# A change to a kernel

A Trainium2 kernel in Tile for eight cores. Each change is traced through the code before it is run; then its result is given, and at the end why.

## The inputs

From the reference program:

~~~python
kernel_name = 'mk_prb_d1_jaxref_r8_989fe9'
_drawn_inputs = setup_float32
def setup_float32(seed: int=0):
    np.random.seed(seed)
    _w = jnp.asarray
    def _L0_attn_setup():
        import jax, jax.numpy as jnp
        import numpy as np
        H = 16
        TOPK_RATIO = 0.05
        LN_EPS = 1e-05
        def _layernorm(t, gamma, beta):
            mu = t.mean(-1, keepdims=True)
            var = t.var(-1, keepdims=True)
            return (t - mu) * jax.lax.rsqrt(var + LN_EPS) * gamma + beta
        key = jax.random.key(0)
        ks = jax.random.split(key, 4)
        B, N, C = (2, 256, 128)
        x = jax.random.normal(ks[0], (B, N, C), dtype=jnp.float32)
        Wqkv = jax.random.normal(ks[1], (3 * C, C), dtype=jnp.float32) * (1.0 / np.sqrt(C))
        Wproj = jax.random.normal(ks[2], (C, C), dtype=jnp.float32) * (1.0 / np.sqrt(C))
        return {'x': x, 'Wqkv': Wqkv, 'bqkv': jnp.zeros((3 * C,), jnp.float32), 'q_gamma': jnp.ones((C // H,), jnp.float32), 'q_beta': jnp.zeros((C // H,), jnp.float32), 'k_gamma': jnp.ones((C // H,), jnp.float32), 'k_beta': jnp.zeros((C // H,), jnp.float32), 'alpha': jnp.full((H,), 0.5, jnp.float32), 'Wproj': Wproj, 'bproj': jnp.zeros((C,), jnp.float32)}
    _L0_attn_in = _L0_attn_setup()
    def _L0_ffn_setup():
        import jax, jax.numpy as jnp
        import numpy as np
        NUM_OPS, B, T, D = (8, 8, 64, 128)
        key = jax.random.key(0)
        k1, k2, k3, k4 = jax.random.split(key, 4)
        x = jax.random.normal(k1, (B, T, D), dtype=jnp.float32)
        W = jax.random.normal(k2, (NUM_OPS, D, D), dtype=jnp.float32) * 0.02
        b = jnp.zeros((NUM_OPS, D), dtype=jnp.float32)
        logits = 0.001 * jax.random.normal(k3, (NUM_OPS,), dtype=jnp.float32)
        u = jax.random.uniform(k4, (NUM_OPS,), dtype=jnp.float32, minval=1e-06, maxval=1.0 - 1e-06)
        return {'x': x, 'W': W, 'b': b, 'logits': logits, 'u': u}
    _L0_ffn_in = _L0_ffn_setup()
    _d = {'L0_attn_x': _L0_attn_in['x'], 'L0_attn_Wqkv': _L0_attn_in['Wqkv'], 'L0_attn_bqkv': _L0_attn_in['bqkv'], 'L0_attn_q_gamma': _L0_attn_in['q_gamma'], 'L0_attn_q_beta': _L0_attn_in['q_beta'], 'L0_attn_k_gamma': _L0_attn_in['k_gamma'], 'L0_attn_k_beta': _L0_attn_in['k_beta'], 'L0_attn_alpha': _L0_attn_in['alpha'], 'L0_attn_Wproj': _L0_attn_in['Wproj'], 'L0_attn_bproj': _L0_attn_in['bproj'], 'L0_ffn_W': _L0_ffn_in['W'], 'L0_ffn_b': _L0_ffn_in['b'], 'L0_ffn_logits': _L0_ffn_in['logits'], 'L0_ffn_u': _L0_ffn_in['u']}
    _x0 = _d['L0_attn_x']
    _d['L0_attn_x'] = jax.random.normal(jax.random.fold_in(jax.random.key(0), 1), (32, 256, 128), dtype=_x0.dtype)
    del _x0
    return _d
def setup_float32(seed=0):
    import zlib
    import numpy as np
    out = dict(_drawn_inputs(seed))
    spreads = {'L0_attn_bqkv': (0.0, 0.1),
     'L0_attn_q_gamma': (1.0, 0.2),
     'L0_attn_q_beta': (0.0, 0.1),
     'L0_attn_k_gamma': (1.0, 0.2),
     'L0_attn_k_beta': (0.0, 0.8),
     'L0_attn_alpha': (0.5, 0.6),
     'L0_attn_bproj': (0.0, 0.1),
     'L0_ffn_b': (0.0, 0.1)}
    factors = {}
    for name, (base, spread) in spreads.items():
        noise = np.random.default_rng([zlib.crc32(name.encode()), seed]).standard_normal(out[name].shape)
        drawn = base * np.exp(spread * noise) if base else spread * noise
        out[name] = jnp.asarray(drawn.astype(out[name].dtype))
    for name, factor in factors.items():
        out[name] = (out[name] * factor).astype(out[name].dtype)
    return out
def setup_inputs():
    return {k: jnp.asarray(v).astype(jnp.bfloat16) for k, v in setup_float32(0).items()}
~~~

## The kernel

This version passes the check below.

~~~python
import numpy as np
import ml_dtypes
import concourse.bass as bass
from concourse import mybir
F32, F16, BF16, F32R = mybir.dt.float32, mybir.dt.float16, mybir.dt.bfloat16, mybir.dt.float32r
ALU = mybir.AluOpType
AF = mybir.ActivationFunctionType
AX = mybir.AxisListType
NB = 4
SCALE = 1.0 / float(np.sqrt(8.0))
EPS = 1e-5
def input_shard_spec():
    return {"L0_attn_x": (("core_a", "core_b", "hbm"), None, None)}
def kernel(tc, ins, outs):
    nc = tc.nc
    V, A, G, T, S = nc.vector, nc.scalar, nc.gpsimd, nc.tensor, nc.sync
    x, out = ins["L0_attn_x"], outs[0]
    blk = (np.arange(128)[:, None] // 8 == np.arange(128)[None, :] // 8).astype(np.float32)
    eye = np.eye(128, dtype=np.float32)
    sel = np.zeros((128, 4, 128), np.float32)
    for g in range(4):
        for j in range(4):
            for d in range(8):
                sel[32 * g + 8 * j + d, j, 32 * g + d] = 1.0
    one_rows = np.zeros((128, 1), np.float32)
    for g in range(4):
        one_rows[32 * g + 8:32 * g + 11] = 1.0
    c16 = nc.inline_tensor(np.concatenate([eye, eye - blk / 8, blk], 1).astype(np.float16), name="c16")
    cs16 = nc.inline_tensor(sel.reshape(128, 512).astype(np.float16), name="cs16")
    c32 = nc.inline_tensor(np.concatenate([one_rows, np.tile(np.arange(8, dtype=np.float32), (128, 1))], 1), name="c32")
    pad = np.zeros((128, 3, 4, 32), np.float32)
    for j in range(4):
        for a, val in enumerate((1.0, 2e-8, 1e-8)):
            pad[:, a, j, 8 * j:8 * j + 8] = val
    cbf = nc.inline_tensor(pad.reshape(128, 384).astype(ml_dtypes.bfloat16), name="cbf")
    with (
        tc.sbuf_pool(name="const", bufs=1) as cp,
        tc.sbuf_pool(name="batch", bufs=2) as bp,
        tc.sbuf_pool(name="work", bufs=4) as wp,
        tc.psum_pool(name="ps", bufs=1) as pp,
    ):
        xts = [cp.tile([128, 2, 128], BF16, name=f"xt{b}") for b in range(NB)]
        S.dma_start(out=xts[0][:], in_=x[0].rearrange("(p t) c -> p t c", t=2))
        wq = cp.tile([128, 3, 128], BF16, name="wq")
        A.dma_start(out=wq[:], in_=ins["L0_attn_Wqkv"].rearrange("(s o) c -> o s c", s=3))
        k16 = cp.tile([128, 3, 128], F16, name="k16")
        S.dma_start(out=k16[:], in_=c16[:, :].rearrange("p (a b) -> p a b", a=3))
        ident, cmat, bmask = k16[:, 0, :], k16[:, 1, :], k16[:, 2, :]
        A.preload_act_table_set("natural_log_exp_and_others")
        rw = cp.tile([1, 640], BF16, name="rw")
        off, o = {}, 0
        for nm in ("L0_attn_bqkv", "L0_attn_q_gamma", "L0_attn_k_gamma", "L0_attn_q_beta", "L0_attn_k_beta",
                   "L0_attn_alpha", "L0_attn_bproj", "L0_ffn_logits", "L0_ffn_u"):
            n = ins[nm].shape[0]
            off[nm] = (o, n)
            o += n
        def row(nm, lo=0, n=None):
            a, m = off[nm]
            return rw[0:1, a + lo:a + lo + (m if n is None else n)]
        def load_row(eng, nm):
            eng.dma_start(out=row(nm), in_=ins[nm][:].unsqueeze(0))
        load_row(S, "L0_attn_bqkv")
        bavg = cp.tile([128, 128], F32R, name="bavg")
        A.activation(bavg[:], bmask, AF.Copy, scale=0.125)
        kc32 = cp.tile([128, 9], F32, name="kc32")
        for nm in ("L0_attn_k_gamma", "L0_attn_k_beta", "L0_attn_q_gamma", "L0_attn_q_beta"):
            load_row(S, nm)
        S.dma_start(out=kc32[:], in_=c32[:, :])
        onerow, iota = kc32[:, 0:1], kc32[:, 1:9]
        ksel = cp.tile([128, 4, 128], F16, name="ksel")
        S.dma_start(out=ksel[:], in_=cs16[:, :].rearrange("p (j c) -> p j c", j=4))
        S.dma_start(out=xts[1][:], in_=x[1].rearrange("(p t) c -> p t c", t=2))
        wp_ = cp.tile([128, 128], BF16, name="wp_")
        S.dma_start(out=wp_[:], in_=ins["L0_attn_Wproj"][:, :])
        load_row(S, "L0_attn_alpha")
        onesp = cp.tile([128, 3, 4, 32], BF16, name="onesp")
        S.dma_start(out=onesp[:], in_=cbf[:, :].rearrange("p (a j c) -> p a j c", a=3, j=4))
        for nm in ("L0_ffn_logits", "L0_ffn_u", "L0_attn_bproj"):
            load_row(S, nm)
        wb = cp.tile([128, 8, 128], BF16, name="wb")
        S.dma_start(out=wb[:], in_=ins["L0_ffn_W"].rearrange("n d e -> d n e"))
        fb = cp.tile([8, 128], BF16, name="fb")
        S.dma_start(out=fb[:], in_=ins["L0_ffn_b"][:, :])
        for b in range(2, NB):
            S.dma_start(out=xts[b][:], in_=x[b].rearrange("(p t) c -> p t c", t=2))
        epst = cp.tile([128, 1], F32, name="epst")
        V.memset(epst[:], EPS)
        ones = cp.tile([1, 128], BF16, name="ones")
        V.memset(ones[:], 1.0)
        KP = [cp.tile([128, 4, 256], F16, name=f"KP{b}") for b in range(NB)]
        QP = [cp.tile([128, 4, 256], F16, name=f"QP{b}") for b in range(NB)]
        QTM = [cp.tile([128, 2, 4, 4, 32], F16, name=f"QTM{b}") for b in range(2)]
        VP = [cp.tile([128, 2, 16, 32], BF16, name=f"VP{b}") for b in range(2)]
        VS = [cp.tile([128, 2, 132], BF16, name=f"VS{b}") for b in range(2)]
        for b in range(2):
            G.memset(QTM[b][:], 0.0)
            G.memset(VP[b][:], 0.0)
            G.memset(VS[b][:], 1.0)
        pw = pp.tile([128, 512], F32, name="pw", tag="st", bufs=2)
        T.matmul(pw[:, 0:128], lhsT=wq[:, 0, :], rhs=cmat, start=True, stop=True)
        T.matmul(pw[:, 128:256], lhsT=wq[:, 1, :], rhs=cmat, start=True, stop=True)
        T.matmul(pw[:, 256:384], lhsT=wq[:, 2, :], rhs=ident, start=True, stop=True)
        pc = pp.tile([128, 16], F32, name="pc", tag="st", bufs=2)
        for i in range(2):
            T.matmul(pc[:, i:i + 1], lhsT=row("L0_attn_bqkv", 128 * i, 128), rhs=ones[0:1, 0:1], start=True, stop=True)
        wqk = cp.tile([128, 256], F16, name="wqk")
        A.copy(out=wqk[:], in_=pw[:, 0:256])
        bqk = cp.tile([128, 2], BF16, name="bqk")
        A.copy(out=bqk[:], in_=pc[:, 0:2])
        T.matmul(pc[:, 8:10], lhsT=cmat, rhs=bqk[:], start=True, stop=True)
        bqc = cp.tile([128, 2], F32, name="bqc")
        wv = cp.tile([128, 128], BF16, name="wv")
        gb = cp.tile([128, 4], F32, name="gb")
        def more_consts():
            A.copy(out=bqc[:], in_=pc[:, 8:10])
            rx = cp.tile([1, 4, 16, 8], BF16, name="rx")
            V.tensor_copy(rx[:], row("L0_attn_q_gamma", 0, 32).rearrange("p (i d) -> p i d", i=4).unsqueeze(2).to_broadcast([1, 4, 16, 8]))
            for i in range(4):
                T.matmul(pc[:, 2 + i:3 + i], lhsT=rx[0:1, i].rearrange("p a d -> p (a d)"), rhs=ones[0:1, 0:1], start=True, stop=True)
            V.tensor_copy(gb[:], pc[:, 2:6])
            A.copy(out=wv[:], in_=pw[:, 256:384])
        late = {}
        def late_consts():
            pw2 = pp.tile([128, 512], F32, name="ms", tag="ms", bufs=2)
            T.matmul(pw2[:, 0:128], lhsT=wp_[:], rhs=ident, start=True, stop=True)
            wpt = cp.tile([128, 128], BF16, name="wpt")
            A.copy(out=wpt[:], in_=pw2[:, 0:128])
            yield
            al = cp.tile([128, 6], F32, name="al")
            pa = pp.tile([128, 32], F32, name="pa", tag="ms", bufs=2)
            ax = cp.tile([1, 16, 8], BF16, name="ax")
            G.tensor_copy(ax[:], row("L0_attn_alpha").unsqueeze(2).to_broadcast([1, 16, 8]))
            T.matmul(pa[:, 0:1], lhsT=ax[:].rearrange("p a d -> p (a d)"), rhs=ones[0:1, 0:1], start=True, stop=True)
            T.matmul(pa[:, 8:16], lhsT=ones[:], rhs=row("L0_ffn_logits"), start=True, stop=True)
            T.matmul(pa[:, 16:24], lhsT=ones[:], rhs=row("L0_ffn_u"), start=True, stop=True)
            lu = cp.tile([128, 2, 8], F32, name="lu")
            A.copy(out=lu[:].rearrange("p a b -> p (a b)"), in_=pa[:, 8:24])
            alb = cp.tile([128, 1], F32, name="alb")
            A.copy(out=alb[:], in_=pa[:, 0:1])
            A.activation(al[:, 0:1], alb[:], AF.Abs)
            A.activation(al[:, 1:2], al[:, 0:1], AF.Exp, scale=-1.0)
            A.activation(al[:, 2:3], alb[:], AF.Sign)
            yield
            V.tensor_scalar(al[:, 1:2], al[:, 1:2], 1.0, None, op0=ALU.add)
            V.reciprocal(al[:, 3:4], al[:, 1:2])
            V.tensor_scalar(al[:, 3:4], al[:, 3:4], -0.5, None, op0=ALU.add)
            V.tensor_tensor(al[:, 3:4], al[:, 3:4], al[:, 2:3], op=ALU.mult)
            V.tensor_scalar(al[:, 4:5], al[:, 3:4], 0.5, None, op0=ALU.add)
            V.tensor_scalar(al[:, 5:6], al[:, 3:4], -1.0, 0.5, op0=ALU.mult, op1=ALU.add)
            late.update(wpt=wpt, a=al[:, 4:5], na=al[:, 5:6])
            yield
            lm = cp.tile([128, 8], F32, name="lm")
            V.max(out=lm[:], in_=lu[:, 0, :])
            el = cp.tile([128, 8], F32, name="el")
            A.activation(el[:], lu[:, 0, :], AF.Exp, bias=lm[:, 0:1], scale=-1.0)
            lnu = cp.tile([128, 8], F32, name="lnu")
            A.activation(lnu[:], lu[:, 1, :], AF.Ln)
            yield
            sc = cp.tile([128, 8], F32, name="sc")
            V.tensor_tensor(sc[:], el[:], lnu[:], op=ALU.mult)
            sm = cp.tile([128, 8], F32, name="sm")
            V.max(out=sm[:], in_=sc[:])
            si = cp.tile([128, 8], mybir.dt.uint32, name="si")
            V.max_index(out=si[:], in_max=sm[:], in_values=sc[:])
            sif = cp.tile([128, 1], F32, name="sif")
            V.tensor_copy(sif[:], si[:, 0:1])
            oh = cp.tile([128, 8], F32, name="oh")
            V.tensor_scalar(oh[:], iota, sif[:], None, op0=ALU.is_equal)
            oh16 = cp.tile([128, 8], F16, name="oh16")
            V.tensor_scalar(oh16[:], iota, sif[:], None, op0=ALU.is_equal)
            yield
            po = pp.tile([8, 128], F16, name="po", tag="ms", bufs=2)
            T.transpose(po[:], oh16[:], ident)
            ohT = cp.tile([8, 128], BF16, name="ohT")
            A.copy(out=ohT[:], in_=po[:])
            wsel = cp.tile([128, 128], F32, name="wsel")
            wtmp = cp.tile([128, 128], F32, name="wtmp")
            G.tensor_scalar(wsel[:], wb[:, 0, :], oh[:, 0:1], 1.0, op0=ALU.mult, op1=ALU.mult)
            for i in range(1, 8):
                yield
                G.tensor_scalar(wtmp[:], wb[:, i, :], oh[:, i:i + 1], 1.0, op0=ALU.mult, op1=ALU.mult)
                G.tensor_tensor(wsel[:], wsel[:], wtmp[:], op=ALU.add)
            wf = cp.tile([128, 128], BF16, name="wf")
            G.tensor_copy(wf[:], wsel[:])
            late.update(wf=wf, ohT=ohT)
        st = {}
        every = [cp.tile([128, 8, 256], BF16, name=f"every{b}") for b in range(NB)]
        def prologue(b):
            s = st[b] = {}
            xt = xts[b]
            E0 = b == 0
            bs = bp.tile([128, 2, 6], F32, name="bs")
            mv = bp.tile([128, 2, 2], F32, name="mv")
            for t in range(2):
                V.bn_stats(out=bs[:, t, :], in_=xt[:, t, :])
            for t in range(2):
                V.bn_aggr(out=mv[:, t, :], in_=bs[:, t, :])
            yield
            rs = bp.tile([128, 2], F32, name="rs")
            A.activation(rs[:], mv[:, :, 1], AF.Ln, bias=epst[:])
            A.activation(rs[:], rs[:], AF.Exp, scale=-0.5)
            yield
            nm = bp.tile([128, 2], F32, name="nm")
            V.scalar_tensor_tensor(nm[:], mv[:, :, 0], -1.0, rs[:], op0=ALU.mult, op1=ALU.mult)
            xn = bp.tile([128, 2, 128], F16, name="xn")
            for t in range(2):
                V.tensor_scalar(xn[:, t, :], xt[:, t, :], rs[:, t:t + 1], nm[:, t:t + 1], op0=ALU.mult, op1=ALU.add)
            yield
            pt = pp.tile([128, 2, 128], F16, name="pt", tag="ms", bufs=2)
            xnT = s["xnT"] = bp.tile([128, 256], F16, name="xnT", bufs=4)
            for t in range(2):
                T.transpose(pt[:, t, :], xn[:, t, :], ident)
            A.copy(out=xnT[:], in_=pt[:])
            yield
            pq = pp.tile([128, 2, 256], F32, name="pq", tag="ms", bufs=2)
            sq = bp.tile([128, 2, 256], F32R, name="sq")
            for i in (1, 0):
                T.matmul(pq[:, i, :], lhsT=wqk[:, 128 * i:128 * i + 128], rhs=xnT[:], start=True, stop=True)
            for i in (1, 0):
                A.activation(sq[:, i, :], pq[:, i, :], AF.Square, bias=bqc[:, i:i + 1])
            yield
            rq = bp.tile([128, 2, 256], F32, name="rq")
            pv = pp.tile([128, 2, 256], F32, name="pv", tag="ms", bufs=2)
            for i in (1, 0):
                T.matmul(pv[:, i, :], lhsT=bavg[:], rhs=sq[:, i, :], start=True, stop=True)
            if E0:
                for i in (1, 0):
                    A.activation(rq[:, i, :], pv[:, i, :], AF.Ln, bias=epst[:])
                    A.activation(rq[:, i, :], rq[:, i, :], AF.Exp, scale=-0.5)
            else:
                A.activation(rq[:], pv[:], AF.Ln, bias=epst[:])
                A.activation(rq[:], rq[:], AF.Exp, scale=-0.5)
            yield
            yield
            qn = bp.tile([128, 2, 256], F32, name="qn")
            qk = bp.tile([128, 2, 256], F16, name="qk")
            for i in (1, 0):
                V.scalar_tensor_tensor(qn[:, i, :], pq[:, i, :], bqc[:, i:i + 1], rq[:, i, :], op0=ALU.add, op1=ALU.mult)
                (V if E0 else G).tensor_scalar(qk[:, i, :], qn[:, i, :], gb[:, i:i + 1], gb[:, 2 + i:3 + i], op0=ALU.mult, op1=ALU.add)
            yield
            def pad_out(i, jj):
                pz = pp.tile([128, 2, 256], F32, name="pz", tag="ms", bufs=2)
                for j2 in range(2):
                    T.matmul(pz[:, j2, :], lhsT=ksel[:, 2 * jj + j2, :], rhs=qk[:, i, :], start=True, stop=True)
                dst = (KP if i else QP)[b][:, 2 * jj:2 * jj + 2, :]
                if i:
                    A.activation(dst, pz[:], AF.Identity, bias=onerow)
                elif E0 and jj == 0:
                    V.tensor_copy(dst, pz[:])
                else:
                    A.copy(out=dst, in_=pz[:])
            if E0:
                pad_out(1, 0)
                pad_out(0, 0)
                yield
                pad_out(1, 1)
                pad_out(0, 1)
            else:
                pad_out(1, 0)
                pad_out(1, 1)
                yield
                pad_out(0, 0)
                pad_out(0, 1)
            yield
            ptk = pp.tile([128, 2, 2, 128], F16, name="ptk", tag="ms", bufs=2)
            for t in range(2):
                for i in range(2):
                    T.transpose(ptk[:, t, i, :], qk[:, i, 128 * t:128 * t + 128], ident)
            qtm = QTM[b % 2]
            for t in range(2):
                A.copy(out=qtm[:, t, :, :, 0:8].rearrange("p j g d -> p g j d"),
                       in_=ptk[:, t, 0, :].rearrange("p (g j d) -> p g j d", g=4, j=4))
            yield
            mx = bp.tile([128, 64], F32, name="mx")
            tk = ptk[:].rearrange("p t i (h d) -> p (t i h) d", d=8)
            V.tensor_reduce(mx[:], tk, axis=AX.X, op=ALU.max)
            ls = bp.tile([128, 64, 8], F16, name="ls")
            V.tensor_tensor(ls[:], tk, mx[:].unsqueeze(2).to_broadcast([128, 64, 8]), op=ALU.subtract)
            pvv = pp.tile([128, 2, 128], F32, name="pvv", tag="ms", bufs=2)
            for t in range(2):
                T.matmul(pvv[:, t, :], lhsT=xnT[:, 128 * t:128 * t + 128], rhs=wv[:], start=True, stop=False)
                T.matmul(pvv[:, t, :], lhsT=ones[:], rhs=row("L0_attn_bqkv", 256, 128), start=False, stop=True)
            vs, vp = VS[b % 2], VP[b % 2]
            A.copy(out=vs[:, :, 0:128], in_=pvv[:])
            yield
            ex = bp.tile([128, 2, 2, 128], F16, name="ex")
            A.activation(ex[:], ls[:].rearrange("p (t i h) d -> p t i (h d)", t=2, i=2), AF.Exp)
            for t in range(2):
                a = vp[:, t]
                dst = bass.AP(a.tensor, a.offset, [list(a.ap[0]), [128, 4], [40, 4], [1, 8]])
                G.tensor_copy(dst, vs[:, t, 0:128].rearrange("p (g j d) -> p g j d", g=4, j=4))
            yield
            sk = bp.tile([128, 2, 16], F32, name="sk")
            V.tensor_reduce(sk[:], ex[:, :, 1, :].rearrange("p t (h d) -> p t h d", d=8), axis=AX.X, op=ALU.add)
            V.reciprocal(sk[:], sk[:])
            kf = bp.tile([128, 2, 16, 8], F16, name="kf")
            for t in range(2):
                G.tensor_tensor(kf[:, t], ex[:, t, 1, :].rearrange("p (h d) -> p h d", d=8),
                                sk[:, t, :].unsqueeze(2).to_broadcast([128, 16, 8]), op=ALU.mult)
            pe = pp.tile([128, 2, 128], F16, name="pe", tag="ms", bufs=2)
            for t in range(2):
                T.transpose(pe[:, t, :], ex[:, t, 0, :], ident)
            eqT = bp.tile([128, 256], F16, name="eqT")
            A.copy(out=eqT[:], in_=pe[:])
            yield
            pkv = pp.tile([128, 132], F32, name="pkv", tag="ms", bufs=2)
            for t in range(2):
                T.matmul(pkv[:, 0:129], lhsT=kf[:, t].rearrange("p h d -> p (h d)"), rhs=vs[:, t, 0:129], start=(t == 0), stop=(t == 1))
            yield
            kvb = bp.tile([128, 128], BF16, name="kvb")
            ks = bp.tile([128, 1], F32, name="ks")
            ksb = bp.tile([128, 128], F16, name="ksb")
            V.tensor_scalar(ks[:], pkv[:, 128:129], 1e-6, None, op0=ALU.add)
            V.tensor_tensor(kvb[:], pkv[:, 0:128], bmask, op=ALU.mult)
            V.tensor_scalar(ksb[:], bmask, ks[:], None, op0=ALU.mult)
            yield
            pl = pp.tile([128, 2, 256], F32, name="pl", tag="ms", bufs=2)
            T.matmul(pl[:, 0, :], lhsT=kvb[:], rhs=eqT[:], start=True, stop=True)
            T.matmul(pl[:, 1, :], lhsT=ksb[:], rhs=eqT[:], start=True, stop=True)
            rl = bp.tile([128, 256], F32, name="rl")
            A.activation(rl[:], pl[:, 1, :], AF.Ln)
            A.activation(rl[:], rl[:], AF.Exp, scale=-1.0)
            yield
            ol = s["ol"] = bp.tile([128, 256], F32, name="ol", bufs=3)
            V.scalar_tensor_tensor(ol[:], pl[:, 0, :], late["na"], rl[:], op0=ALU.mult, op1=ALU.mult)
        U = {}
        NU = 4 * NB
        NH = 4 * NU
        def scores(n):
            u, g = divmod(n, 4)
            b, j = divmod(u, 4)
            qp, kp = QP[b], KP[b]
            if g == 0:
                U[u] = dict(m8=wp.tile([128, 2, 4, 16], F32, name="m8"), es={})
            ps = U[u]["ps", g] = pp.tile([128, 2, 256], F32, name="sc", tag="sc", bufs=2)
            for t in range(2):
                T.matmul(ps[:, t, :], lhsT=qp[32 * g:32 * g + 8, j, 128 * t:128 * t + 128],
                         rhs=kp[32 * g:32 * g + 8, j, :], start=True, stop=True)
                yield
        def topk(n):
            u, g = divmod(n, 4)
            ps, m8 = U[u].pop(("ps", g)), U[u]["m8"]
            s2 = wp.tile([128, 2, 256], F32, name="s2")
            for t in range(2):
                V.max(out=m8[:, t, g, 0:8], in_=ps[:, t, :])
            for t in range(2):
                V.match_replace(out=s2[:, t, :], in_to_replace=m8[:, t, g, 0:8], in_values=ps[:, t, :], imm_value=-3.0e38)
            for t in range(2):
                V.max(out=m8[:, t, g, 8:16], in_=s2[:, t, :])
        def stats(u, g0=0, g1=4, eng=None):
            eng = eng or G
            b, j = divmod(u, 4)
            m8, qtm = U[u]["m8"], QTM[b % 2]
            v1, v12, v13 = m8[:, :, g0:g1, 0], m8[:, :, g0:g1, 11], m8[:, :, g0:g1, 12]
            q8, q9, q10 = (qtm[:, :, j, g0:g1, r] for r in (8, 9, 10))
            mg = wp.tile([128, 2, g1 - g0], F32, name="mg")
            A.activation(mg[:], v1, AF.Abs, scale=4e-6)
            eng.tensor_scalar(q8, v1, -1.0, 1.0, op0=ALU.mult, op1=ALU.mult)
            w = wp.tile([128, 2, g1 - g0], F32, name="w")
            eng.tensor_tensor(w[:], v12, v13, op=ALU.add)
            eng.tensor_scalar(w[:], w[:], -0.5, 0.0, op0=ALU.mult, op1=ALU.add)
            eng.tensor_tensor(w[:], w[:], mg[:], op=ALU.add)
            eng.tensor_tensor(w[:], w[:], q8, op=ALU.subtract)
            eng.tensor_copy(q9, w[:])
            eng.tensor_tensor(q10, w[:], q9, op=ALU.subtract)
        def stats_t(u, g0=0, g1=4):
            b, j = divmod(u, 4)
            qtm = QTM[b % 2]
            lo, hi = 32 * g0, 32 * g1
            pqa = pp.tile([128, 2, 128], F16, name="pqa", tag="pqa", bufs=1)
            for t in range(2):
                T.transpose(pqa[lo:hi, t, :], qtm[:, t, j, g0:g1].rearrange("p g r -> p (g r)"), ident)
            if g0 == 0:
                U[u]["qa"] = wp.tile([128, 256], F16, name="qa", bufs=3)
            A.copy(out=U[u]["qa"][lo:hi, :], in_=pqa[lo:hi].rearrange("p t n -> p (t n)"))
        def wexp(n):
            u, g = divmod(n, 4)
            b, j = divmod(u, 4)
            kp, qa = KP[b], U[u]["qa"]
            pE = pp.tile([128, 2, 256], F32, name="st", tag="st", bufs=2)
            for mh in range(2):
                T.matmul(pE[:, mh, :], lhsT=kp[32 * g:32 * g + 9, j, 128 * mh:128 * mh + 128],
                         rhs=qa[32 * g:32 * g + 9, :], start=True, stop=True)
                yield
            e = wp.tile([128, 2, 256], F16, name="e", bufs=16)
            A.activation(e[:], pE[:], AF.Exp, scale=SCALE)
            U[u]["es"][g] = [e]
        def wsel_(n, on_dve):
            u, g = divmod(n, 4)
            b, j = divmod(u, 4)
            kp, qa = KP[b], U[u]["qa"]
            pT = pp.tile([128, 2, 256], F32, name="st", tag="st", bufs=2)
            for mh in range(2):
                T.matmul(pT[:, mh, :], lhsT=kp[32 * g:32 * g + 11, j, 128 * mh:128 * mh + 128],
                         rhs=qa[32 * g:32 * g + 11, :], start=True, stop=True)
                yield
            em = wp.tile([128, 2, 256], F16, name="em", bufs=12)
            e = U[u]["es"][g][0]
            if on_dve:
                V.scalar_tensor_tensor(em[:], pT[:], 0.0, e[:], op0=ALU.is_ge, op1=ALU.mult)
            else:
                sg = wp.tile([128, 2, 256], F16, name="sg", bufs=6)
                A.activation(sg[:], pT[:], AF.Sign)
                G.tensor_tensor(em[:], e[:], sg[:], op=ALU.mult)
            U[u]["es"][g] += [em, on_dve]
        def interleave(*gens):
            gens = list(gens)
            while gens:
                for gen in list(gens):
                    if next(gen, 1) is not None:
                        gens.remove(gen)
        def av_mm(u, mh, heads=range(4)):
            b, j = divmod(u, 4)
            if "av" not in st[b]:
                st[b]["av"] = pp.tile([128, 2, 256], F32, name="av", tag="av", bufs=1)
            av, es = st[b]["av"], U[u]["es"]
            both = (("v", 0, 0), ("v", 1, 0), (0, 0, 1), (0, 1, 1), (1, 0, 1))
            kept = (("v", 1, 0), (0, 1, 1), (2, 0, 1))
            for k in range(5):
                for g in heads:
                    plan = kept if es[g][2] else both
                    if k >= len(plan):
                        continue
                    which, src, slot = plan[k]
                    lhsT = VP[b % 2][:, mh, 4 * g + j, :] if which == "v" else onesp[:, which, j, :]
                    last = j == 3 and mh == 1 and (k == len(plan) - 1 or (slot == 0 and plan[k + 1][2] == 1))
                    T.matmul(av[32 * g:32 * g + 32, slot, :], lhsT=lhsT, rhs=es[g][src][:, mh, :],
                             start=(j == 0 and mh == 0 and k == 0), stop=last, skip_group_check=True)
        def epilogue(b, cc):
            s = st[b]
            av = s["av"]
            tail = b == NB - 1
            pf = pp.tile([128, 2, 128], F32, name="pf", tag="pqa", bufs=1)
            def proj_pre():
                for t in range(2):
                    T.matmul(pf[:, t, :], lhsT=s["xnT"][:, 128 * t:128 * t + 128], rhs=late["wf"][:], start=(t == 0), stop=False, skip_group_check=True)
                    T.matmul(pf[:, t, :], lhsT=ident, rhs=xts[b][:, t, :], start=False, stop=False, skip_group_check=True)
                    T.matmul(pf[:, t, :], lhsT=late["ohT"][:], rhs=fb[:], start=False, stop=False, skip_group_check=True)
                    T.matmul(pf[:, t, :], lhsT=ones[:], rhs=row("L0_attn_bproj"), start=False, stop=False, skip_group_check=True)
            if tail:
                proj_pre()
                yield
            rd = bp.tile([128, 256], F32, name="rd")
            A.activation(rd[:], av[:, 1, :], AF.Ln)
            A.activation(rd[:], rd[:], AF.Exp, scale=-1.0)
            yield
            o1 = bp.tile([128, 256], F32, name="o1")
            V.scalar_tensor_tensor(o1[:], av[:, 0, :], late["a"], rd[:], op0=ALU.mult, op1=ALU.mult)
            oT = bp.tile([128, 256], BF16, name="oT")
            (V if tail else G).tensor_tensor(oT[:], o1[:], s["ol"][:], op=ALU.add)
            yield
            if not tail:
                proj_pre()
            for t in range(2):
                T.matmul(pf[:, t, :], lhsT=oT[:, 128 * t:128 * t + 128], rhs=late["wpt"][:], start=False, stop=True, skip_group_check=True)
            fin = bp.tile([128, 2, 128], BF16, name="fin")
            A.copy(out=fin[:], in_=pf[:])
            cc.remote_dma_broadcast_einops(every[b][:], fin[:].rearrange("p t c -> p (t c)"), remote_sem=cc.sems[b], repeat="R p f -> S p R f")
            cc.wait_inc(cc.sems[b], 16, acquire=[every[b][:]])
            S.dma_start(out=out.rearrange("(r b) (p t) c -> b p r (t c)", b=NB, t=2)[b], in_=every[b][:])
        LU = NU - 1
        ND = 4 * LU - 3
        e_at, t_at = {}, {}
        for n in range(4 * LU - 4):
            e_at.setdefault(n + 6, []).append(n)
            t_at.setdefault(n + 8, []).append(n)
        n0 = 4 * LU - 4
        e_at.setdefault(n0 + 6, []).extend([n0, n0 + 1])
        e_at.setdefault(n0 + 7, []).extend([n0 + 2, n0 + 3])
        t_at.setdefault(n0 + 7, []).append(n0)
        with (
            tc.manual_schedule(),
            tc.collective(replica_groups=[list(range(8))], shared_outs=[e[:] for e in every], sems=NB) as cc,
        ):
            pro0 = prologue(0)
            for k in range(9):
                next(pro0)
                if k == 3:
                    more_consts()
            gens = [pro0, late_consts()]
            interleave(scores(0))
            for i in range(NH):
                u, g = divmod(i, 4)
                work = [scores(i + 1)] if i + 1 < NH else []
                es, ts = e_at.get(i, []), t_at.get(i, [])
                interleave(*work, *[wexp(n) for n in es[:1]], *[wsel_(n, False) for n in ts[:1]])
                interleave(*[wexp(n) for n in es[1:]])
                interleave(*[wsel_(n, False) for n in ts[1:]])
                topk(i)
                if g == 0 and u:
                    stats(u - 1)
                if g == 1 and u:
                    stats_t(u - 1)
                if u == LU and g == 1:
                    stats(u, 0, 2)
                k = i - 13
                if k >= 0 and k % 4 in (0, 1):
                    av_mm(k // 4, k % 4)
                    if k % 16 == 13:
                        gens.append(epilogue(k // 16, cc))
                        continue
                if i % 16 == 2 and i // 16 + 1 < NB:
                    gens.append(prologue(i // 16 + 1))
                for gen in list(gens):
                    for _ in range(2 if i < 4 else 1):
                        if next(gen, 1) is not None:
                            gens.remove(gen)
                            break
            for gen in gens:
                for _ in gen:
                    pass
            stats(LU, 2, 4, V)
            av_mm(LU - 2, 0)
            av_mm(LU - 2, 1)
            stats_t(LU, 0, 2)
            for n in (n0 + 1, n0 + 2, n0 + 3):
                interleave(wsel_(n, True))
            interleave(wexp(n0 + 4))
            interleave(wsel_(n0 + 4, True))
            stats_t(LU, 2, 4)
            interleave(wexp(n0 + 5))
            interleave(wsel_(n0 + 5, True))
            av_mm(LU - 1, 0)
            av_mm(LU - 1, 1)
            epi = epilogue(NB - 1, cc)
            next(epi)
            for n in (n0 + 6, n0 + 7):
                interleave(wexp(n))
                interleave(wsel_(n, True))
            for hs in ((0, 1), (2, 3)):
                for mh in range(2):
                    av_mm(LU, mh, hs)
            for _ in epi:
                pass
~~~

## The check

Each version is built for the chip and then run in the instruction-level simulator with its race detector on. The run must end, and the outputs must be finite and agree with the reference within bounds. A version can fail by a data race, a semaphore race, a deadlock, NaN or inf, wrong values, a read of memory that it has not written, or a refusal by the build. The simulator fills memory that was never written with NaN and refuses most reads of bytes that still belong to an earlier tile. Tile gives a tile its slot at its first write; tiles of one tag take their slots in the order in which the code first writes them, while other ready work may be reordered; a deadlock over slots is found when the kernel is built.

## Change 1, to the kernel above

~~~diff
--- before.py
+++ after.py
@@ -22,11 +22,14 @@
         for j in range(4):
             for d in range(8):
                 sel[32 * g + 8 * j + d, j, 32 * g + d] = 1.0
+    selq = sel.copy()
+    for g in range(4):
+        selq[:, :, 32 * g + 16:32 * g + 24] = sel[:, :, 32 * g:32 * g + 8]
     one_rows = np.zeros((128, 1), np.float32)
     for g in range(4):
         one_rows[32 * g + 8:32 * g + 11] = 1.0
     c16 = nc.inline_tensor(np.concatenate([eye, eye - blk / 8, blk], 1).astype(np.float16), name="c16")
-    cs16 = nc.inline_tensor(sel.reshape(128, 512).astype(np.float16), name="cs16")
+    cs16 = nc.inline_tensor(np.stack([sel, selq], 1).reshape(128, 1024).astype(np.float16), name="cs16")
     c32 = nc.inline_tensor(np.concatenate([one_rows, np.tile(np.arange(8, dtype=np.float32), (128, 1))], 1), name="c32")
     pad = np.zeros((128, 3, 4, 32), np.float32)
     for j in range(4):
@@ -67,8 +70,8 @@
             load_row(S, nm)
         S.dma_start(out=kc32[:], in_=c32[:, :])
         onerow, iota = kc32[:, 0:1], kc32[:, 1:9]
-        ksel = cp.tile([128, 4, 128], F16, name="ksel")
-        S.dma_start(out=ksel[:], in_=cs16[:, :].rearrange("p (j c) -> p j c", j=4))
+        ksel = cp.tile([128, 2, 4, 128], F16, name="ksel")
+        S.dma_start(out=ksel[:], in_=cs16[:, :].rearrange("p (a j c) -> p a j c", a=2, j=4))
         S.dma_start(out=xts[1][:], in_=x[1].rearrange("(p t) c -> p t c", t=2))
         wp_ = cp.tile([128, 128], BF16, name="wp_")
         S.dma_start(out=wp_[:], in_=ins["L0_attn_Wproj"][:, :])
@@ -92,7 +95,22 @@
         QTM = [cp.tile([128, 2, 4, 4, 32], F16, name=f"QTM{b}") for b in range(2)]
         VP = [cp.tile([128, 2, 16, 32], BF16, name=f"VP{b}") for b in range(2)]
         VS = [cp.tile([128, 2, 132], BF16, name=f"VS{b}") for b in range(2)]
+        KE = [[cp.tile([128, 4, 256], F16, name=f"KE{b}{g}") for g in range(4)] for b in range(2)]
+        KT = [[cp.tile([128, 4, 256], F16, name=f"KT{b}{g}") for g in range(4)] for b in range(2)]
+        KD = [[cp.tile([128, 4, 128], F16, name=f"KD{b}{g}") for g in range(4)] for b in range(2)]
+        KN = [cp.tile([128, 4, 128], F16, name=f"KN{b}") for b in range(2)]
+        B8 = [cp.tile([128, 2, 4, 9], F32, name=f"B8{b}") for b in range(3)]
+        for t_ in B8:
+            V.memset(t_[:], 3.0e38)
+        idr = cp.tile([128, 2, 128], F32R, name="idr")
+        for i, c in enumerate((1.0, -1.0)):
+            A.activation(idr[:, i, :], ident, AF.Copy, scale=c)
+        def zero(t_):
+            G.memset(t_[:].rearrange("p j n -> p (j n)").bitcast(F32), 0.0)
         for b in range(2):
+            for ts_ in (KE, KD, KT):
+                for t_ in ts_[b]:
+                    zero(t_)
             G.memset(QTM[b][:], 0.0)
             G.memset(VP[b][:], 0.0)
             G.memset(VS[b][:], 1.0)
@@ -241,7 +259,7 @@
             def pad_out(i, jj):
                 pz = pp.tile([128, 2, 256], F32, name="pz", tag="ms", bufs=2)
                 for j2 in range(2):
-                    T.matmul(pz[:, j2, :], lhsT=ksel[:, 2 * jj + j2, :], rhs=qk[:, i, :], start=True, stop=True)
+                    T.matmul(pz[:, j2, :], lhsT=ksel[:, 1 - i, 2 * jj + j2, :], rhs=qk[:, i, :], start=True, stop=True)
                 dst = (KP if i else QP)[b][:, 2 * jj:2 * jj + 2, :]
                 if i:
                     A.activation(dst, pz[:], AF.Identity, bias=onerow)
@@ -249,18 +267,32 @@
                     V.tensor_copy(dst, pz[:])
                 else:
                     A.copy(out=dst, in_=pz[:])
+            def spread():
+                for g in range(4):
+                    lo = 32 * g
+                    S.dma_start(out=KD[b % 2][g][lo:lo + 8], in_=KP[b][lo:lo + 8, :, 128:256])
+                    S.dma_start(out=KD[b % 2][g][lo + 16:lo + 24], in_=KN[b % 2][lo:lo + 8])
+                    S.dma_start(out=KE[b % 2][g][lo:lo + 9], in_=KP[b][lo:lo + 9])
+                for g in range(4):
+                    lo = 32 * g
+                    S.dma_start(out=KT[b % 2][g][lo:lo + 11], in_=KP[b][lo:lo + 11])
             if E0:
                 pad_out(1, 0)
+                V.tensor_scalar(KN[0][:, 0:2, :], KP[0][:, 0:2, 0:128], -1.0, None, op0=ALU.mult)
                 pad_out(0, 0)
                 yield
                 pad_out(1, 1)
+                V.tensor_scalar(KN[0][:, 2:4, :], KP[0][:, 2:4, 0:128], -1.0, None, op0=ALU.mult)
                 pad_out(0, 1)
+                spread()
             else:
                 pad_out(1, 0)
                 pad_out(1, 1)
+                G.tensor_scalar(KN[b % 2][:], KP[b][:, :, 0:128], -1.0, 1.0, op0=ALU.mult, op1=ALU.mult)
                 yield
                 pad_out(0, 0)
                 pad_out(0, 1)
+                spread()
             yield
             ptk = pp.tile([128, 2, 2, 128], F16, name="ptk", tag="ms", bufs=2)
             for t in range(2):
@@ -326,32 +358,73 @@
         U = {}
         NU = 4 * NB
         NH = 4 * NU
+        def diff(n):
+            pd = pp.tile([128, 2, 2, 128], F32, name="dd", tag="dd", bufs=1)
+            for k in range(2):
+                u, g = divmod(n + k, 4)
+                b, j = divmod(u, 4)
+                lo = 32 * g
+                for t in range(2):
+                    q = QP[b][:, j, 128 * t:128 * t + 128]
+                    if u < 2:
+                        T.matmul(pd[:, k, t, :], lhsT=q[lo:lo + 8], rhs=KP[b][lo:lo + 8, j, 128:256], start=True, stop=False, skip_group_check=True)
+                        T.matmul(pd[:, k, t, :], lhsT=q[lo:lo + 8], rhs=KN[b][lo:lo + 8, j, :], start=False, stop=True, skip_group_check=True)
+                    else:
+                        T.matmul(pd[:, k, t, :], lhsT=q, rhs=KD[b % 2][g][:, j, :], start=True, stop=True, skip_group_check=True)
+            r = wp.tile([128, 2, 2, 128], F32R, name="r", bufs=3)
+            A.activation(r[:], pd[:], AF.Relu)
+            U["r", n], U["r", n + 1] = r[:, 0], r[:, 1]
         def scores(n):
             u, g = divmod(n, 4)
             b, j = divmod(u, 4)
-            qp, kp = QP[b], KP[b]
+            lo = 32 * g
             if g == 0:
                 U[u] = dict(m8=wp.tile([128, 2, 4, 16], F32, name="m8"), es={})
             ps = U[u]["ps", g] = pp.tile([128, 2, 256], F32, name="sc", tag="sc", bufs=2)
             for t in range(2):
-                T.matmul(ps[:, t, :], lhsT=qp[32 * g:32 * g + 8, j, 128 * t:128 * t + 128],
-                         rhs=kp[32 * g:32 * g + 8, j, :], start=True, stop=True)
-                yield
-        def topk(n):
+                q = QP[b][:, j, 128 * t:128 * t + 128]
+                if u < 2:
+                    T.matmul(ps[:, t, :], lhsT=q[lo:lo + 8], rhs=KP[b][lo:lo + 8, j, :], start=True, stop=False, skip_group_check=True)
+                else:
+                    T.matmul(ps[:, t, :], lhsT=q, rhs=KE[b % 2][g][:, j, :], start=True, stop=False, skip_group_check=True)
+            r = U.pop(("r", n))
+            for i in range(2):
+                T.matmul(ps[:, :, 128 * i:128 * i + 128], lhsT=idr[:, i, :], rhs=r, start=False, stop=True, skip_group_check=True)
+        def topk(n, mid1=None, mid2=None):
             u, g = divmod(n, 4)
-            ps, m8 = U[u].pop(("ps", g)), U[u]["m8"]
-            s2 = wp.tile([128, 2, 256], F32, name="s2")
-            for t in range(2):
-                V.max(out=m8[:, t, g, 0:8], in_=ps[:, t, :])
-            for t in range(2):
-                V.match_replace(out=s2[:, t, :], in_to_replace=m8[:, t, g, 0:8], in_values=ps[:, t, :], imm_value=-3.0e38)
+            ps, m8, b8 = U[u].pop(("ps", g)), U[u]["m8"], B8[u % 3]
+            s2 = wp.tile([128, 2, 128], F32, name="s2")
+            for t in range(2):
+                V.max(out=m8[:, t, g, 0:8], in_=ps[:, t, 0:128])
+            for t in range(2):
+                V.match_replace(out=s2[:, t, :], in_to_replace=m8[:, t, g, 0:8], in_values=ps[:, t, 0:128], imm_value=-3.0e38)
+            if mid1:
+                mid1()
+            for t in range(2):
+                V.max(out=b8[:, t, g, 1:9], in_=ps[:, t, 128:256])
+            if mid2:
+                mid2()
             for t in range(2):
                 V.max(out=m8[:, t, g, 8:16], in_=s2[:, t, :])
+        def merge(u, g0=0, g1=4):
+            n = g1 - g0
+            m8, b8 = U[u]["m8"][:], B8[u % 3][:]
+            mn = wp.tile([128, 2, n, 2, 7], F32, name="mn")
+            for t in range(2):
+                av = bass.AP(m8.tensor, m8.offset + 64 * t + 16 * g0 + 11, [list(m8.ap[0]), [16, n], [1, 2], [-1, 7]])
+                bv = bass.AP(b8.tensor, b8.offset + 36 * t + 9 * g0, [list(b8.ap[0]), [9, n], [0, 2], [1, 7]])
+                V.tensor_tensor(mn[:, t], av, bv, op=ALU.min)
+            U[u]["mn", g0] = mn
+        def merge2(u, g0=0, g1=4):
+            vw = wp.tile([128, 2, g1 - g0, 2], F32, name="vw")
+            V.tensor_reduce(vw[:], U[u].pop(("mn", g0))[:], axis=AX.X, op=ALU.max)
+            U[u]["vw", g0] = vw
         def stats(u, g0=0, g1=4, eng=None):
             eng = eng or G
             b, j = divmod(u, 4)
             m8, qtm = U[u]["m8"], QTM[b % 2]
-            v1, v12, v13 = m8[:, :, g0:g1, 0], m8[:, :, g0:g1, 11], m8[:, :, g0:g1, 12]
+            vw = U[u].pop(("vw", g0))
+            v1, v12, v13 = m8[:, :, g0:g1, 0], vw[:, :, :, 0], vw[:, :, :, 1]
             q8, q9, q10 = (qtm[:, :, j, g0:g1, r] for r in (8, 9, 10))
             mg = wp.tile([128, 2, g1 - g0], F32, name="mg")
             A.activation(mg[:], v1, AF.Abs, scale=4e-6)
@@ -367,33 +440,34 @@
             b, j = divmod(u, 4)
             qtm = QTM[b % 2]
             lo, hi = 32 * g0, 32 * g1
-            pqa = pp.tile([128, 2, 128], F16, name="pqa", tag="pqa", bufs=1)
+            pqa = pp.tile([128, 2, 128], F16, name="pqa", tag="st", bufs=2)
             for t in range(2):
                 T.transpose(pqa[lo:hi, t, :], qtm[:, t, j, g0:g1].rearrange("p g r -> p (g r)"), ident)
             if g0 == 0:
                 U[u]["qa"] = wp.tile([128, 256], F16, name="qa", bufs=3)
             A.copy(out=U[u]["qa"][lo:hi, :], in_=pqa[lo:hi].rearrange("p t n -> p (t n)"))
+        def keys(n, rows):
+            u, g = divmod(n, 4)
+            b, j = divmod(u, 4)
+            qa = U[u]["qa"]
+            if u == NU - 1:
+                return KP[b][32 * g:32 * g + rows, j, :], qa[32 * g:32 * g + rows, :]
+            return (KE if rows == 9 else KT)[b % 2][g][:, j, :], qa[:]
         def wexp(n):
             u, g = divmod(n, 4)
-            b, j = divmod(u, 4)
-            kp, qa = KP[b], U[u]["qa"]
+            kp, qa = keys(n, 9)
             pE = pp.tile([128, 2, 256], F32, name="st", tag="st", bufs=2)
             for mh in range(2):
-                T.matmul(pE[:, mh, :], lhsT=kp[32 * g:32 * g + 9, j, 128 * mh:128 * mh + 128],
-                         rhs=qa[32 * g:32 * g + 9, :], start=True, stop=True)
-                yield
+                T.matmul(pE[:, mh, :], lhsT=kp[:, 128 * mh:128 * mh + 128], rhs=qa, start=True, stop=True)
             e = wp.tile([128, 2, 256], F16, name="e", bufs=16)
             A.activation(e[:], pE[:], AF.Exp, scale=SCALE)
             U[u]["es"][g] = [e]
         def wsel_(n, on_dve):
             u, g = divmod(n, 4)
-            b, j = divmod(u, 4)
-            kp, qa = KP[b], U[u]["qa"]
+            kp, qa = keys(n, 11)
             pT = pp.tile([128, 2, 256], F32, name="st", tag="st", bufs=2)
             for mh in range(2):
-                T.matmul(pT[:, mh, :], lhsT=kp[32 * g:32 * g + 11, j, 128 * mh:128 * mh + 128],
-                         rhs=qa[32 * g:32 * g + 11, :], start=True, stop=True)
-                yield
+                T.matmul(pT[:, mh, :], lhsT=kp[:, 128 * mh:128 * mh + 128], rhs=qa, start=True, stop=True)
             em = wp.tile([128, 2, 256], F16, name="em", bufs=12)
             e = U[u]["es"][g][0]
             if on_dve:
@@ -403,12 +477,6 @@
                 A.activation(sg[:], pT[:], AF.Sign)
                 G.tensor_tensor(em[:], e[:], sg[:], op=ALU.mult)
             U[u]["es"][g] += [em, on_dve]
-        def interleave(*gens):
-            gens = list(gens)
-            while gens:
-                for gen in list(gens):
-                    if next(gen, 1) is not None:
-                        gens.remove(gen)
         def av_mm(u, mh, heads=range(4)):
             b, j = divmod(u, 4)
             if "av" not in st[b]:
@@ -430,8 +498,10 @@
             s = st[b]
             av = s["av"]
             tail = b == NB - 1
-            pf = pp.tile([128, 2, 128], F32, name="pf", tag="pqa", bufs=1)
+            pf = None
             def proj_pre():
+                nonlocal pf
+                pf = pp.tile([128, 2, 128], F32, name="pf", tag="sc" if tail else "st", bufs=2)
                 for t in range(2):
                     T.matmul(pf[:, t, :], lhsT=s["xnT"][:, 128 * t:128 * t + 128], rhs=late["wf"][:], start=(t == 0), stop=False, skip_group_check=True)
                     T.matmul(pf[:, t, :], lhsT=ident, rhs=xts[b][:, t, :], start=False, stop=False, skip_group_check=True)
@@ -478,21 +548,29 @@
                 if k == 3:
                     more_consts()
             gens = [pro0, late_consts()]
-            interleave(scores(0))
+            diff(0)
+            diff(2)
+            scores(0)
             for i in range(NH):
                 u, g = divmod(i, 4)
-                work = [scores(i + 1)] if i + 1 < NH else []
-                es, ts = e_at.get(i, []), t_at.get(i, [])
-                interleave(*work, *[wexp(n) for n in es[:1]], *[wsel_(n, False) for n in ts[:1]])
-                interleave(*[wexp(n) for n in es[1:]])
-                interleave(*[wsel_(n, False) for n in ts[1:]])
-                topk(i)
+                if i + 1 < NH:
+                    scores(i + 1)
+                if i % 2 and i + 4 < NH:
+                    diff(i + 3)
                 if g == 0 and u:
+                    topk(i, lambda: merge(u - 1), lambda: merge2(u - 1))
                     stats(u - 1)
+                elif u == LU and g == 2:
+                    topk(i, lambda: merge(u, 0, 2), lambda: merge2(u, 0, 2))
+                    stats(u, 0, 2)
+                else:
+                    topk(i)
+                for n in e_at.get(i, []):
+                    wexp(n)
+                for n in t_at.get(i, []):
+                    wsel_(n, False)
                 if g == 1 and u:
                     stats_t(u - 1)
-                if u == LU and g == 1:
-                    stats(u, 0, 2)
                 k = i - 13
                 if k >= 0 and k % 4 in (0, 1):
                     av_mm(k // 4, k % 4)
@@ -509,24 +587,26 @@
             for gen in gens:
                 for _ in gen:
                     pass
+            merge(LU, 2, 4)
+            merge2(LU, 2, 4)
             stats(LU, 2, 4, V)
             av_mm(LU - 2, 0)
             av_mm(LU - 2, 1)
             stats_t(LU, 0, 2)
             for n in (n0 + 1, n0 + 2, n0 + 3):
-                interleave(wsel_(n, True))
-            interleave(wexp(n0 + 4))
-            interleave(wsel_(n0 + 4, True))
+                wsel_(n, True)
+            wexp(n0 + 4)
+            wsel_(n0 + 4, True)
             stats_t(LU, 2, 4)
-            interleave(wexp(n0 + 5))
-            interleave(wsel_(n0 + 5, True))
+            wexp(n0 + 5)
+            wsel_(n0 + 5, True)
             av_mm(LU - 1, 0)
             av_mm(LU - 1, 1)
             epi = epilogue(NB - 1, cc)
             next(epi)
             for n in (n0 + 6, n0 + 7):
-                interleave(wexp(n))
-                interleave(wsel_(n, True))
+                wexp(n)
+                wsel_(n, True)
             for hs in ((0, 1), (2, 3)):
                 for mh in range(2):
                     av_mm(LU, mh, hs)
~~~

### Trace

1. The hunks in order.
 - `selq`, `cs16`, `ksel`: the selection matrix gets a second copy that also writes q into rows 32g+16..32g+23. `ksel` becomes [128,2,4,128].
 - New SBUF tiles: KE, KT, KD (per batch parity and g), KN, B8 (three), `idr` (F32R, plus and minus identity), with memsets.
 - `pad_out`: indexes `ksel[:, 1 - i, ...]`. `spread()` issues DMAs from KP and KN into KD, KE, KT; KN is the negated lower half.
 - `diff`: new PSUM tag "dd" with bufs=1, and an F32R tile `r` with bufs=3.
 - `scores`: base products, then two identity matmuls adding +r and -r.
 - `topk`, `merge`, `merge2`, `stats`: the halves of 128 are ranked apart and merged.
 - `stats_t`, `pf`: tag "pqa" goes; they use "st" or "sc". `keys`, `wexp`, `wsel_` use full 128-row operands; `interleave` goes.
 - The main loop and tail are rescheduled.

2. PSUM space. Tags are st 2, ms 2, sc 2, av 1, dd 1, which is 8 banks. `pd` [128,2,2,128] F32 is 512 words, one bank. The eight banks per partition are filled exactly, so space holds.

3. SBUF growth per partition. KE takes 8 x 2 KiB = 16 KiB, KT 16, KD 8, KN 2, `idr` 1, `ksel` +1, `r` 3 x 2 = 6, with small B8 and mn; `s2` shrinks by 4. Growth is about 47 KiB. The large old tiles are: `every` 16, KP and QP 16, `e` 16, `em` 12, `sg` 6, `s2` 8, `bp` tiles near 35, constants near 20. The sum stays well below the roughly 208 KiB usable.

4. Are all rows of the full-height operands written? KE, KD and KT are zeroed whole through `zero(t_)`; 4*256 F16 elements are 512 F32 words, and 4*128 are 256, so the bitcast is even. The DMAs then fill 8+8, 9 or 11 rows. KP is written on all 128 rows by `A.activation(dst, pz[:], AF.Identity, bias=onerow)`, QP by the copies, KN by the negation on all rows. `qa` for u < 15 is written with g0=0, g1=4 on all 128 rows. For u = 15 it is written in halves, and `if u == NU - 1` restricts the operand to 9 or 11 rows. No unwritten byte is read.

5. Is the difference algebra right? KD[g] holds k_hi at lo..lo+7 and -k_lo at lo+16..lo+23, and QP holds q at both places by `selq`. So `pd` = s_hi - s_lo, and `r` = relu of it. Intended: s_lo + r = max, s_hi - r = min. In `diff` for u < 2, each region gets start=True immediately followed by its own start=False; a later start on the same bank comes after that pair is complete, so no partial sum is lost there.

6. Does `scores` keep its partial sums? `ps` is [128,2,256] F32: 512 words, exactly one 2 KiB bank. The loop issues
 - t=0: `T.matmul(ps[:, t, :], ..., start=True, stop=False, ...)` on columns 0-255;
 - t=1: the same with start=True on columns 256-511;
 - then `T.matmul(ps[:, :, 128 * i:128 * i + 128], lhsT=idr[:, i, :], rhs=r, start=False, ...)`, for i=0 on columns 0-127 and 256-383, for i=1 on 128-255 and 384-511.
 The Trainium skill's PSUM page states that a first matmul clears the written bits over the whole 2 KiB bank in the quadrants it writes, whichever columns it addresses, and that a later matmul overwrites where the bit is clear. All outputs span 128 partitions, so all four quadrants. After t=0 bits 0-255 are set. The t=1 start clears bits 0-511 and sets 256-511. The i=0 matmul then adds r on 256-383 but overwrites 0-127; i=1 adds on 384-511 and overwrites 128-255.

7. Could another line rescue it? `skip_group_check=True` suppresses a check and changes no bit. TensorE writes land in issue order, so the t=1 start is always between. Is whole-bank clearing something the kernel itself relies on? Yes: `av_mm` uses `start=(j == 0 and mh == 0 and k == 0)`, only for slot 0, while slot 1 begins with start=False in the same bank, reused batch after batch. Likewise `pf` uses `start=(t == 0)`. Both need the bank-wide clear. First trip n=0 (u<2 branch), middle n=32 and last n=63 (KE branch) all have the same start=True on both t, so every head is affected.

8. The effect. For t=0 tokens, `ps` lower half becomes r = relu(s_hi - s_lo), and the upper half becomes -r. v1, the 12th and 13th values are ranks of differences, not of scores. `q9` and `q10` thus carry a wrong threshold for half of the tokens. A difference has wider spread than a score, so the kept set is of a different size and varies by row. The selected keys change in `wsel_`, and so the attention output `o1`. The shift by v1 would cancel in the normalisation; the threshold does not. Values stay finite: scores are bounded through layer-normed 8-vectors, F16 exp has room, and the denominator keeps its `2e-8` term above zero.

9. Remaining places. `merge`: the 12th of the union is the max over i of min(a[11-i], b[i-1]), with `B8` column 0 at 3.0e38; since each pair's minimum is below its maximum, i up to 6 suffices, giving the count 7. Offsets 64t+16*g0+11 and 36t+9*g0 stay inside [2,4,16] and [2,4,9]. The operands are SBUF. B8 columns 1:9 are written in `topk` before.

10. Slots of `r`: diff(0), diff(2), then diff(4) at i=1 after scores(2), and diff(6) at i=3 after scores(4) reuses slot 0, whose reads by scores(0) and scores(1) are issued. "dd" is read by one Relu before reuse. For batch 2, `prologue` joins at i=18, loses one turn at i=26, and reaches `spread()` at i=28; diff(32) comes at i=29. KD[0]'s batch-0 readers ended earlier. No slot cycle shows.

11. Weighing: the one fault found is the second start=True in `scores`, certain on every schedule, silent, and producing finite numbers. No race, space or build refusal is visible ahead of it. The only doubt is whether the residual-dominated output hides the wrong selection within the bounds; a wrong threshold on half the tokens of every head is expected to show. The forecast is wrong values.

Verdict before the run: it gives wrong values (chance of passing: 6 in 100).

### Result

The version failed with a data race.

~~~text
concourse.bass_interp.WorkerRaceCondition: Worker process crashed during simulation: 1 (exit code 1), 2 (exit code 1), 3 (exit code 1), 4 (exit code 1), 5 (exit code 1), 6 (exit code 1), 7 (exit code 1), 8 (exit code 1)
Worker 1 raised bass_rust.PsumBankConflict: PSUM bank conflict (core 0): PE WRITE(dd_307) and the earlier PE WRITE(dd_307) both use PSUM bank 4, partitions 0-31, and nothing orders them: the earlier instruction is PE instruction #46 and engine PE is only synchronized with PE instructions through #38. PSUM collision: two Tensor Engine matmuls from different row tiles (stationary operands at SBUF partitions 0 and 32, tiling mode 32x128) write the same PSUM bank quadrant (partitions 0-127 and 0-127) without ordering. The PE array runs different row tiles of one tiling mode concurrently; on trn2 t [cut]
Prior Instruction I-311 :  PE Matmult out=[dt.float32@dd_307_set+128:[[512, 128], [1, 128]]] in=[dt.float16@KN0_185_set:[[512, 8], [1, 128]], dt.float16@QP0_151_set+128:[[1024, 8], [1, 128]]] start_tensor_calc=False stop_tensor_calc=True tile_size=(32, 128) tile_position=(0, 0) ldweights=False  layer=timed_kernel
Current Instruction I-312 :  PE Matmult out=[dt.float32@dd_307_set+256:[[512, 128], [1, 128]]] in=[dt.float16@KP0_147_set+32896:[[1024, 8], [1, 128]], dt.float16@QP0_151_set+32768:[[1024, 8], [1, 128]]] start_tensor_calc=True stop_tensor_calc=False tile_size=(32, 128) tile_position=(32, 0) ldweights=False  layer=timed_kernel
Prior Instruction Traceback:
File "kernel.py", line 551, in kernel
diff(0)
File "kernel.py", line 371, in diff
T.matmul(pd[:, k, t, :], lhsT=q[lo:lo + 8], rhs=KN[b][lo:lo + 8, j, :], start=False, stop=True, skip_group_check=True)
~~~

## Trying a fix

I-311 and I-312 are neighbouring products of `diff(0)`. Within dd_307, offset +128 is k=0, t=1 and offset +256 is k=1, t=0. For u < 2 the operands start at `lo`, which is 0 and then 32, so two row tiles of mode 32x128 write bank 4. PE is synchronized only through #38, while the earlier write is #46; the message is cut after that. The single `pd` of `diff` for both heads set it off. A repair must put an evacuation between the heads. All eight banks are taken, and spread() has not run yet, so each early head takes `dd` anew, after the previous Relu. The base products of `scores` use one row tile per bank, but its second start=True is the separate fault of step 6 and is mended too.

~~~diff
--- before.py
+++ after.py
@@ -360,6 +360,8 @@
         NH = 4 * NU
         def diff(n):
-            pd = pp.tile([128, 2, 2, 128], F32, name="dd", tag="dd", bufs=1)
+            r = wp.tile([128, 2, 2, 128], F32R, name="r", bufs=3)
             for k in range(2):
+                if k == 0 or n < 8:
+                    pd = pp.tile([128, 2, 2, 128], F32, name="dd", tag="dd", bufs=1)
                 u, g = divmod(n + k, 4)
                 b, j = divmod(u, 4)
@@ -372,6 +374,7 @@
                     else:
                         T.matmul(pd[:, k, t, :], lhsT=q, rhs=KD[b % 2][g][:, j, :], start=True, stop=True, skip_group_check=True)
-            r = wp.tile([128, 2, 2, 128], F32R, name="r", bufs=3)
-            A.activation(r[:], pd[:], AF.Relu)
+                if k == 1 or n < 8:
+                    k0 = k if n < 8 else 0
+                    A.activation(r[:, k0:k + 1], pd[:, k0:k + 1], AF.Relu)
             U["r", n], U["r", n + 1] = r[:, 0], r[:, 1]
         def scores(n):
@@ -385,7 +388,7 @@
                 q = QP[b][:, j, 128 * t:128 * t + 128]
                 if u < 2:
-                    T.matmul(ps[:, t, :], lhsT=q[lo:lo + 8], rhs=KP[b][lo:lo + 8, j, :], start=True, stop=False, skip_group_check=True)
+                    T.matmul(ps[:, t, :], lhsT=q[lo:lo + 8], rhs=KP[b][lo:lo + 8, j, :], start=(t == 0), stop=False, skip_group_check=True)
                 else:
-                    T.matmul(ps[:, t, :], lhsT=q, rhs=KE[b % 2][g][:, j, :], start=True, stop=False, skip_group_check=True)
+                    T.matmul(ps[:, t, :], lhsT=q, rhs=KE[b % 2][g][:, j, :], start=(t == 0), stop=False, skip_group_check=True)
             r = U.pop(("r", n))
             for i in range(2):
~~~

For n < 8 each `dd` tile now holds one row tile, and the slot's next first write waits for the Relu. Bank and SBUF totals do not change. In `scores` the t=0 start clears the bank, t=1 overwrites its clear columns, and both identity products add. No slot cycle shows, since each Relu is issued before the next `dd` write. What remains is the F32R rounding of `r` near the threshold, or another hidden fault; passing is likely. Chance of passing: 82 in 100.

The patched version passed the check.

The run confirms the two repairs together, the split in `diff` and the `start` flags in `scores`; neither was tested alone, and the patched version was not run on a chip. The split cures the fault: for n < 8 the second head's products wait for the first head's Relu, which gives up their overlap and doubles those Relus. "spread() has not run yet" holds for `diff(0)` and `diff(2)`; at `diff(4)` and `diff(6)` it has been issued. "A repair must put an evacuation between the heads" is too strict: the rule asks only that the two row tiles be ordered or use different banks, and the Relu is the wait that this patch uses. The code shows no other place to mend.

## Why change 1 failed

The deciding rule stands on the Trainium skill's PSUM page: different row tiles may not write one bank at the same time, and software must order them. Disjoint columns do not help.

A chip would be harmed: that page reports error 1004 at four or more fp32 columns per matmul, and these write 128.

In the kernel before the change, `scores(n)` gave each head its own `sc` tile, with a single `g`.

The trace in hindsight. Step 5 went wrong. It took up the `u < 2` branch and closed with "so no partial sum is lost there", testing only the written bits. The start partitions were not listed. Its clause "a later start on the same bank comes after that pair is complete" is false between the two heads, since their row tiles differ and nothing makes the second wait for the first. Step 7's "TensorE writes land in issue order" serves for one `g` in `scores`, but queue order does not keep two row tiles from writing one bank at the same time, and step 11's absence of a race is false.

Steps 6 to 8 name a second fault that the message does not show. By the written-bits rule it is real: the second start=True clears the bits of columns 0-255, so the identity matmuls overwrite there. The patched version has `start=(t == 0)` and lacks it. Wrong values from it alone: not run.

Step 3's "about 47 KiB" adds up to nearer 49, without consequence.

To carry over. When a change packs matmuls with fewer than 128 contraction rows into one PSUM tile, list each operand's start partition: different row tiles of one tiling mode in one bank and quadrant need a wait or an explicit drain between them, even at disjoint columns.
